# A change to a kernel

A Trainium2 kernel in Tile for eight cores. Each change is traced through the code before it is run; then its result is given, and at the end why.

## The inputs

From the reference program:

~~~python
kernel_name = 'mk_adaln_ffn_d1_seqx_r4_d07a2f'
~~~

The reference program's inputs, by name, type and shape, before any split over the cores:

~~~text
x: bfloat16 [64, 64, 1024]
cond_512: bfloat16 [64, 128]
L0_cond_weights: bfloat16 [4, 64, 64, 3]
L0_cond_biases: bfloat16 [4, 64]
L0_cond_mod_w: bfloat16 [4, 64, 128]
L0_cond_mod_b: bfloat16 [4, 64]
L0_ffn_W_up: bfloat16 [1024, 1024]
L0_ffn_gate_w: bfloat16 [4, 1024]
L0_ffn_expert_bias: bfloat16 [4]
L0_ffn_lora_A: bfloat16 [4, 8, 1024]
L0_ffn_lora_B: bfloat16 [4, 1024, 8]
~~~

## The kernel

This version passes the check below.

~~~python
import math
from concourse import mybir, bass
from concourse.masks import make_identity
from concourse.libnrt import (
    PhysicalAddress, get_dma_mask_from_physical, logical_to_physical_core_id)
F32 = mybir.dt.float32
BF = mybir.dt.bfloat16
H = mybir.dt.float16
U32 = mybir.dt.uint32
ALU = mybir.AluOpType
ACT = mybir.ActivationFunctionType
AX = mybir.AxisListType
B, C, L, NP = 8, 64, 1024, 4
SC = 1.0 / 24.0
EPS = 1e-8
CORES = ("core_a", "core_b", "hbm")
def input_shard_spec():
    return {"x": (CORES, None, None), "cond_512": (CORES, None)}
def kernel(tc, ins, outs):
    nc = tc.nc
    V, S, G, T, SP = nc.vector, nc.scalar, nc.gpsimd, nc.tensor, nc.sync
    x, cond = ins["x"], ins["cond_512"]
    w, bias = ins["L0_cond_weights"], ins["L0_cond_biases"]
    mw, mb = ins["L0_cond_mod_w"], ins["L0_cond_mod_b"]
    wup, gw = ins["L0_ffn_W_up"], ins["L0_ffn_gate_w"]
    eb, la, lb = ins["L0_ffn_expert_bias"], ins["L0_ffn_lora_A"], ins["L0_ffn_lora_B"]
    out = outs[0].rearrange("b t h -> (b t) h")
    with (
        tc.sbuf_pool(name="cst", bufs=1) as K,
        tc.sbuf_pool(name="wrk", bufs=2) as W,
        tc.psum_pool(name="psC", bufs=3) as PC,
        tc.psum_pool(name="psA", bufs=2) as PA,
        tc.psum_pool(name="psX", bufs=1) as PX,
        tc.psum_pool(name="psF", bufs=2) as PF,
        tc.manual_schedule(),
    ):
        lo, hi = slice(0, 64), slice(64, 128)
        half = (lo, hi)
        def bank():
            return PC.tile([128, 512], F32, name="pc")
        DUM = K.tile([1, 8], F32, name="DUM")
        V.memset(DUM[:], 1.0)
        WN = K.tile([128, 2, 64, 3], BF, name="WN")
        SP.dma_start(out=WN[lo], in_=w[0:2].rearrange("t o i k -> o t (i k)"))
        SP.dma_start(out=WN[hi], in_=w[2:4].rearrange("t o i k -> o t (i k)"))
        MW = K.tile([128, 2, 128], BF, name="MW")
        S.dma_start(out=MW[:], in_=mw.rearrange("l i d -> (l i) d").rearrange("(t p) d -> p t d", t=2))
        CN = K.tile([8, 128], BF, name="CN")
        S.dma_start(out=CN[:], in_=cond[:, :])
        S.sqrt(DUM[:], DUM[:])
        RB = K.tile([8, 64], BF, name="RB")
        G.dma_start(out=RB[0:4], in_=mb[:, :])
        G.dma_start(out=RB[4:8], in_=bias[:, :])
        XN = K.tile([128, NP, 1032], BF, name="XN")
        xv = x.rearrange("b c l -> (b c) l").rearrange("(p q) l -> q p l", p=NP)
        SP.dma_start(out=XN[:, 0, 4:1028], in_=xv[:, 0])
        SP.dma_start(out=XN[:, 1, 4:1028], in_=xv[:, 1])
        ZW = K.tile([128, 256], BF, name="ZW")
        V.memset(ZW[:], 0.0)
        XW = K.tile([64, 2, B, 8], BF, name="XW")
        V.memset(XW[:], 0.0)
        IB = K.tile([128, 128], BF, name="IB")
        make_identity(nc, IB[:])
        G.dma_start(out=XW[:, 0, :, 1:8], in_=x[:, :, 0:7].rearrange("b c l -> c b l"))
        G.dma_start(out=XW[:, 1, :, 0:7], in_=x[:, :, 1017:1024].rearrange("b c l -> c b l"))
        GAN = K.tile([36, 1024], BF, name="GAN")
        LBN = K.tile([128, 4, 8, 8], BF, name="LBN")
        EB = K.tile([1, 8], BF, name="EB")
        V.memset(EB[:], -3.0e38)
        WT = K.tile([128, 8, 1024], BF, name="WT")
        for k in range(8):
            SP.dma_start_transpose(out=WT[:, k, :], in_=wup[:, k * 128:(k + 1) * 128])
        SP.dma_start(out=XN[:, 2:4, 4:1028], in_=xv[:, 2:4])
        wps = PX.tile([128, 512], F32, name="px")
        def warm(n):
            for _ in range(n):
                T.matmul(wps[:, 0:256], ZW[:, 0:128], ZW[:], start=True, stop=True)
        ONE = K.tile([1, 128], BF, name="ONE")
        V.memset(ONE[:], 1.0)
        V.memset(XN[:, :, 0:4], 0.0)
        V.memset(XN[:, :, 1028:1032], 0.0)
        UU = [K.tile([128, 1032], H, name=f"UU{i}") for i in range(NP)]
        for t in UU:
            V.memset(t[:, 0:3], 0.0)
            V.memset(t[:, 1027:1032], 0.0)
        GAT = K.tile([128, 8, 40], BF, name="GAT")
        V.memset(GAT[:, :, 4:8], 0.0)
        AXT = [K.tile([128, 5, 64], H, name=f"AX{i}") for i in range(8)]
        for t in AXT:
            V.memset(t[:, 0:5:4], 0.0)
        ZMS = [K.tile([128, 128], H, name=f"ZM{i}") for i in range(2)]
        for t in ZMS:
            V.memset(t[:], 0.0)
        CA = K.tile([128, 6, 64], F32, name="CA")
        V.memset(CA[:, 3:6], 0.0)
        XFA = K.tile([128, 2, 64], BF, name="XFA")
        XFB = K.tile([128, 2, 64], BF, name="XFB")
        V.memset(XFA[:], 0.0)
        V.memset(XFB[:], 0.0)
        def win(name, P_, n, dt=H):
            v = n + 1
            s = 8 * v
            t = K.tile([P_, 2 * (s + 1) + 2], dt, name=name)
            V.memset(t[:], 0.0)
            wv = t[:, 1:1 + 2 * s].rearrange("p (w b v) -> p w b v", w=2, b=8)[:, :, :, 0:n - 1]
            rv = (t[:, 0:2 * (s + 1)].rearrange("p (w r) -> p w r", w=2)[:, :, 0:s]
                  .rearrange("p w (b v) -> p w b v", b=8)[:, :, :, 0:n])
            return wv, rv
        X1w, X1r = win("X1", 64, 7)
        Zw, Zr = win("Z", 128, 6)
        Yw, Yr = win("Y", 128, 5)
        IH = K.tile([128, 128], H, name="IH")
        V.tensor_copy(out=IH[:], in_=IB[:])
        I3 = K.tile([128, 128], BF, name="I3")
        V.tensor_scalar(out=I3[:], in0=IB[:], scalar1=3.0, scalar2=None, op0=ALU.mult)
        E = G
        def evec(name, op, a, b, P_=128, dt=F32):
            t = K.tile([P_, 8], dt, name=name)
            if op is None:
                E.tensor_copy(out=t[:], in_=a)
            elif isinstance(b, float):
                E.tensor_scalar(out=t[:], in0=a, scalar1=b, scalar2=None, op0=op)
            else:
                E.tensor_tensor(out=t[:], in0=a, in1=b, op=op)
            return t
        warm(13)
        IOT = K.tile([128, 4, 8], F32, name="IOT")
        G.iota(IOT[:], pattern=[[1, 4], [0, 8]], base=0, channel_multiplier=0,
               allow_small_or_imprecise_dtypes=True)
        C2 = K.tile([128, 2, 64], BF, name="C2")
        W2L = K.tile([64, 64], BF, name="W2L")
        G.tensor_copy(out=C2[lo], in_=WN[hi, 0, :, 1:3].rearrange("p i k -> p k i"))
        G.tensor_copy(out=C2[hi], in_=WN[hi, 0, :, 0:2].rearrange("p i k -> p k i"))
        G.tensor_copy(out=W2L[:], in_=WN[hi, 0, :, 0])
        G.dma_start(out=GAN[0:4], in_=gw[:, :])
        G.dma_start(out=GAN[4:36], in_=la.rearrange("e r h -> (e r) h"))
        SQ = K.tile([128, 2, 64, 3], BF, name="SQ")
        S.activation(out=SQ[:], in_=WN[:], func=ACT.Square)
        MT = K.tile([128, 4, 64], BF, name="MT")
        CT = K.tile([128, 8], BF, name="CT")
        p = bank()
        for t in range(2):
            T.matmul(p[:, t * 128:(t + 1) * 128], MW[:, t, :], IB[:], start=True, stop=True)
        V.tensor_copy(out=MT[:].rearrange("p l i -> p (l i)"), in_=p[:, 0:256])
        pc_ = PA.tile([128, 512], F32, name="pa")
        T.matmul(pc_[:, 0:8], CN[:], IB[0:8, 0:8], start=True, stop=True)
        V.tensor_copy(out=CT[:], in_=pc_[:, 0:8])
        p = bank()
        for t in range(2):
            for k in range(3):
                T.matmul(p[lo, t * 128:(t + 1) * 128], SQ[:, t, :, k], IB[:], start=k == 0, stop=k == 2)
        QT = K.tile([64, 2, 2, 64], BF, name="QT")
        S.copy(QT[:].rearrange("p t l o -> p (t l o)"), p[lo, 0:256])
        ptap = bank()
        def taps(us):
            for u in us:
                for k in range(3):
                    for r in range(2):
                        n = 2 * u + r
                        ks = [q for q in range(3) if 0 <= n - q <= 3]
                        if k in ks:
                            T.matmul(ptap[half[r], u * 128:(u + 1) * 128], WN[:, 1, :, k],
                                     (IB if n - k in (0, 3) else I3)[:], start=k == ks[0], stop=k == ks[-1],
                                     skip_group_check=True)
        wk = WN[:, 1].rearrange("p i k -> p k i")
        p = PA.tile([128, 512], F32, name="pa")
        pr_ = p[:, 0:64].rearrange("p (j b) -> p j b", j=8)
        sel = IB[0:8, 0:8].unsqueeze(2).broadcast_to([8, 8, 8])
        for r in half:
            T.matmul(pr_[r], RB[:], sel, start=True, stop=False, skip_group_check=True)
            for l in range(4):
                T.matmul(pr_[r, l], MT[:, l], CT[:], start=False, stop=l == 3, skip_group_check=True)
        SB = K.tile([128, 8, 8], F32, name="SB")
        V.tensor_copy(out=SB[:], in_=pr_)
        S2 = K.tile([64, 4, 8], BF, name="S2")
        V.tensor_tensor(out=S2[:], in0=SB[lo, 0:4], in1=SB[lo, 0:4], op=ALU.mult)
        pw_ = PA.tile([128, 512], F32, name="pa")
        for k in range(3):
            for r in half:
                T.matmul(pw_[r, k * 128:(k + 1) * 128], WN[:, 0, :, k], IB[:], start=True, stop=True)
        fsc = K.tile([128, NP], F32, name="fsc")
        for s in range(2):
            V.tensor_scalar(out=fsc[half[s]], in0=SB[half[s], 0, s::2], scalar1=SC, scalar2=None, op0=ALU.mult)
        XS = K.tile([64, 2, B, 8], H, name="XS")
        G.tensor_tensor(out=XS[:], in0=XW[:], in1=SB[lo, 0].unsqueeze(1).unsqueeze(3).broadcast_to([64, 2, 8, 8]),
                        op=ALU.mult)
        taps(range(3))
        WF = K.tile([128, 3, 2, 64], BF, name="WF")
        S.copy(WF[:].rearrange("p k l o -> p (k l o)"), pw_[:, 0:384])
        pd = bank()
        for l in range(4):
            for r in half:
                T.matmul(pd[r, l * 8:l * 8 + 8], QT[:, l % 2, l // 2], S2[:, l], start=True, stop=True)
        pv = ptap[:, 0:384].rearrange("p (u l o) -> p u l o", u=3, l=2)
        W1T = K.tile([128, 3, 64], H, name="W1T")
        W3T = K.tile([128, 3, 64], H, name="W3T")
        DM = K.tile([128, 4, 8], F32, name="DM")
        V.tensor_scalar(out=DM[:], in0=pd[:, 0:32].rearrange("p (a b) -> p a b", a=4),
                        scalar1=SC * SC, scalar2=EPS, op0=ALU.mult, op1=ALU.add)
        S.sqrt(DM[:], DM[:])
        S.copy(W3T[:], pv[:, :, 1])
        S.copy(W1T[:], pv[:, :, 0])
        W0S = [K.tile([128, 3, 64], H, name=f"W0S{pr}") for pr in range(NP)]
        def w0s(pr, eng):
            eng.tensor_scalar(out=W0S[pr][:], in0=WF[:, :, 0, :], scalar1=fsc[:, pr:pr + 1], scalar2=None,
                              op0=ALU.mult)
        w0s(0, V)
        V.reciprocal(DM[:, 2], DM[:, 2])
        def sb2(name, a, b, c, P_=128):
            t = K.tile([P_, 8], F32, name=name)
            V.scalar_tensor_tensor(out=t[:], in0=a, scalar=c, in1=b, op0=ALU.mult, op1=ALU.mult)
            return t
        asc = sb2("asc", DM[:, 2], SB[:, 3], 0.125)
        w0s(1, V)
        def ucol(pr, s):
            return half[s ^ (pr % 2)]
        def conv0(prs, h, bk=bank):
            pu = [bk() for _ in prs]
            for k in range(3):
                for pr, q in zip(prs, pu):
                    for s in range(2):
                        T.matmul(q[ucol(pr, s), :], W0S[pr][half[s], k, :],
                                 XN[half[s], pr, 512 * h + k + 3:512 * h + k + 515], start=k == 0, stop=k == 2)
            return pu
        def uevac(pr, h, pu, eng):
            dst = UU[pr][:, 3 + 512 * h:515 + 512 * h]
            (S.copy if eng is S else V.tensor_copy)(dst, pu[:])
        def comp_ax(pr):
            for i, b in enumerate((2 * pr, 2 * pr + 1)):
                if i:
                    S.mul(AXT[b][:, 1:4], W3T[:], asc[:, b:b + 1])
                else:
                    V.tensor_scalar(out=AXT[b][:, 1:4], in0=W3T[:], scalar1=asc[:, b:b + 1], scalar2=None,
                                    op0=ALU.mult)
        def comp_g(pr, bk):
            pgs = [bk() for _ in range(2)]
            for i, pg in enumerate(pgs):
                T.matmul(pg[:, 0:320], C2[:], AXT[2 * pr + i][:], start=True, stop=False, skip_group_check=True)
            for i, pg in enumerate(pgs):
                T.matmul(pg[lo, 128:320], WN[hi, 0, :, 2], AXT[2 * pr + i][hi, 1:4], start=False, stop=True,
                         skip_group_check=True)
                T.matmul(pg[hi, 0:192], W2L[:], AXT[2 * pr + i][lo, 1:4], start=False, stop=True,
                         skip_group_check=True)
            return pgs
        def comp_gs(pr, pgs):
            out_ = []
            for j, pg in enumerate(pgs):
                GS = W.tile([128, 5, 64], H, name=f"GS{j}")
                (S.mul if j else V.tensor_scalar_mul)(GS[:].rearrange("p t o -> p (t o)"), pg[:, 0:320],
                                                      gsc[:, 2 * pr + j:2 * pr + j + 1])
                out_.append(GS)
            return out_
        def comp_h(pr, GS, bk):
            ph = bk()
            for n, d in enumerate((0, -1, 1)):
                for s in range(2):
                    T.matmul(ph[ucol(pr, s), 64 * (d + 1):64 * (d + 6)], W1T[:, 1 - d], GS[s][:], start=n == 0,
                             stop=n == 2, skip_group_check=True)
            return ph
        HS = [K.tile([128, 7, 64], H, name=f"HS{pr}") for pr in range(NP)]
        def comp_hs(pr, ph, eng):
            (S.mul if eng is S else V.tensor_scalar_mul)(HS[pr][:].rearrange("p t o -> p (t o)"), ph[:, 0:448],
                                                         hsc[:, pr:pr + 1])
        def apply_mm(pr, us, po):
            for u in us:
                for s in range(2):
                    r = ucol(pr, s)
                    for h in range(2):
                        T.matmul(po[s][64 * h:64 * h + 64, :], HS[pr][r, u, :],
                                 UU[pr][r, u + 512 * h:u + 512 * h + 512], start=u == 0, stop=u == 6)
        pabank = lambda: PA.tile([128, 512], F32, name="pa")
        pfbank = lambda: PF.tile([128, 512], F32, name="pf")
        def bcast(ap, n):
            return ap.unsqueeze(1).unsqueeze(3).broadcast_to([ap.shape[0], 2, 8, n])
        def stage(P_, n, pw, ps, scale, bvec, wv, sout, fix=None):
            t = W.tile([P_, 2, 8, n], F32, name=f"wt{n}")
            V.tensor_tensor(out=t[:], in0=pw, in1=bcast(scale, n), op=ALU.mult)
            if sout is not None:
                u = W.tile([P_, 8], F32, name="wst")
                V.tensor_tensor(out=u[:], in0=ps, in1=scale, op=ALU.mult)
            if fix is not None:
                fix(t)
            if sout is not None:
                E.tensor_tensor(out=sout, in0=u[:], in1=bvec, op=ALU.add)
            E.tensor_tensor(out=wv, in0=t[:], in1=bcast(bvec, n), op=ALU.add)
        def wview(p, P_, n):
            return p[0:P_, 0:16 * n].rearrange("p (w b n) -> p w b n", w=2, b=8)
        warm(2)
        q0 = conv0((0, 1), 0)
        pL = PX.tile([128, 512], F32, name="px")
        pw0 = wview(pL, 64, 6)
        for k in range(3):
            T.matmul(pw0, WF[lo, k, 0], XS[:, :, :, k:k + 6], start=k == 0, stop=k == 2)
        comp_ax(0)
        V.reciprocal(DM[:, 0:2], DM[:, 0:2])
        g0 = comp_g(0, pabank)
        gsc = sb2("gsc", SB[:, 1], SB[:, 2], SC)
        E = V
        c1 = evec("c1", ALU.mult, SB[lo, 4], DM[lo, 1], 64)
        d01 = sb2("d01", DM[lo, 0], DM[lo, 1], SC, 64)
        E = G
        comp_ax(1)
        stage(64, 6, pw0, None, d01[:], c1[:], X1w, None)
        X1S = evec("X1S", None, c1[:], None, 64, H)
        hsc = K.tile([128, NP], F32, name="hsc")
        hs0 = sb2("hs0", DM[:, 0], DM[:, 1], SC / 4)
        for r, o in ((lo, 0), (hi, 1)):
            G.tensor_copy(out=hsc[r, 0:3:2], in_=hs0[r, o:o + 5:4])
            G.tensor_copy(out=hsc[r, 1:4:2], in_=hs0[r, 3 - o:8 - o:4])
        q1 = conv0((0, 1), 1, pfbank)
        uevac(0, 0, q0[0], S)
        GS0 = comp_gs(0, g0)
        g1 = comp_g(1, bank)
        uevac(1, 0, q0[1], V)
        uevac(0, 1, q1[0], S)
        V.tensor_copy(out=CA[:, 0:3], in_=wk)
        V.scalar_tensor_tensor(out=CA[:, 1:4], in0=wk, scalar=3.0, in1=CA[:, 1:4], op0=ALU.mult, op1=ALU.add)
        V.scalar_tensor_tensor(out=CA[:, 2:5], in0=wk, scalar=3.0, in1=CA[:, 2:5], op0=ALU.mult, op1=ALU.add)
        V.tensor_tensor(out=CA[:, 3:6], in0=wk, in1=CA[:, 3:6], op=ALU.add)
        CV = K.tile([128, 6, 64], H, name="CV")
        G.tensor_copy(out=CV[:], in_=CA[:])
        zb0 = evec("zb0", ALU.mult, SB[:, 5], 2.0)
        zb = evec("zb", ALU.mult, zb0[:], SB[:, 2])
        g4 = evec("g4", ALU.mult, gsc[:], 0.25)
        zq = evec("zq", ALU.mult, zb[:], 0.125)
        CF = K.tile([128, 2, 64], BF, name="CF")
        G.tensor_copy(out=CF[lo, 0], in_=WF[lo, 1, 1])
        G.tensor_copy(out=CF[lo, 1], in_=WF[lo, 0, 1])
        G.tensor_copy(out=CF[hi, 0], in_=WF[hi, 2, 1])
        G.tensor_copy(out=CF[hi, 1], in_=WF[hi, 1, 1])
        G.tensor_copy(out=XFA[hi, 0], in_=WF[hi, 0, 1])
        G.tensor_copy(out=XFB[lo, 1], in_=WF[lo, 2, 1])
        h0 = comp_h(0, GS0, pabank)
        uevac(1, 1, q1[1], V)
        comp_hs(0, h0, S)
        GS1 = comp_gs(1, g1)
        pL = PX.tile([128, 512], F32, name="px")
        pw, p2 = wview(pL, 128, 5), pL[:, 256:264]
        for d in range(3):
            T.matmul(pw, CV[lo, 4 - 2 * d:6 - 2 * d, :], X1r[:, :, :, d:d + 5], start=d == 0, stop=d == 2)
        for d in range(3):
            T.matmul(p2, CV[lo, 4 - 2 * d:6 - 2 * d, :], X1S[:], start=d == 0, stop=d == 2)
        def zfix(t):
            E.tensor_tensor(out=t[lo, 0, :, 0], in0=t[lo, 0, :, 0], in1=zq[lo], op=ALU.subtract)
            E.tensor_tensor(out=t[hi, 1, :, 4], in0=t[hi, 1, :, 4], in1=zq[hi], op=ALU.subtract)
        ZS = K.tile([128, 8], H, name="ZS")
        stage(128, 5, pw, p2, g4[:], zb[:], Zw, ZS[:], zfix)
        LBT = K.tile([128, 1024], BF, name="LBT")
        V.memset(LBT[:], 0.0)
        V.reciprocal(DM[:, 3], DM[:, 3])
        m3 = evec("m3", ALU.mult, asc[:], 8.0 * SC)
        b23 = evec("b23", ALU.mult, SB[:, 6], SB[:, 3])
        osc = evec("osc", ALU.mult, DM[:, 3], SC)
        e8 = evec("e8", ALU.mult, osc[:], 0.125)
        po = [pfbank() for _ in range(2)]
        apply_mm(0, range(0, 1), po)
        h1 = comp_h(1, GS1, bank)
        apply_mm(0, range(1, 3), po)
        comp_hs(1, h1, S)
        pL = PX.tile([128, 512], F32, name="px")
        pw, p2 = wview(pL, 128, 4), pL[:, 256:264]
        for n, (wt, o) in enumerate(((CF, 1), (XFA, 0), (XFB, 2))):
            T.matmul(pw, wt[:], Zr[:, :, :, o:o + 4], start=n == 0, stop=n == 2)
        for n, wt in enumerate((CF, XFA, XFB)):
            T.matmul(p2, wt[:], ZS[:], start=n == 0, stop=n == 2)
        YS = K.tile([128, 8], H, name="YS")
        stage(128, 4, pw, p2, m3[:], b23[:], Yw, YS[:])
        G.dma_start(out=LBN[:].rearrange("p e t r -> p e (t r)"), in_=lb.rearrange("e (p t) r -> p e (t r)", t=8))
        G.dma_start(out=EB[:, 0:4], in_=eb[:].unsqueeze(0))
        apply_mm(0, range(3, 7), po)
        p = PX.tile([128, 512], F32, name="px")
        for h in range(2):
            r = half[h]
            for t in range(3):
                T.matmul(p[r, 256:264], W3T[:, t], YS[:], start=t == 0, stop=t == 2)
            for t in range(3):
                T.matmul(p[r, 0:24].rearrange("p (b n) -> p b n", b=8), W3T[:, t], Yr[:, h, :, t:t + 3],
                         start=t == 0, stop=t == 2)
        E = V
        ob = K.tile([128, 8], F32, name="ob")
        V.tensor_tensor(out=ob[:], in0=p[:, 256:264], in1=e8[:], op=ALU.mult)
        ET = K.tile([128, 8, 3], F32, name="ET")
        b3 = lambda a: a.unsqueeze(2).broadcast_to([128, 8, 3])
        V.tensor_tensor(out=ET[:], in0=p[:, 0:24].rearrange("p (b n) -> p b n", b=8), in1=b3(e8[:]), op=ALU.mult)
        E.tensor_tensor(out=ob[:], in0=ob[:], in1=SB[:, 7], op=ALU.add)
        E.tensor_tensor(out=ET[:], in0=ET[:], in1=b3(SB[:, 7]), op=ALU.add)
        E = G
        LBP = K.tile([128, 8, 4, 8], BF, name="LBP")
        G.tensor_copy(out=LBP[:], in_=LBN[:].rearrange("p e t r -> p t e r"))
        w0s(2, G)
        w0s(3, G)
        cuts = (((0, 512), (512, 512)), ((0, 512), (512, 512)), ((0, 512), (512, 256), (768, 256)),
                ((0, 256), (512, 256), (256, 256), (768, 256)))
        chunks = [(pr, c0, n) for pr in range(NP) for c0, n in cuts[pr]]
        OB = [K.tile([128, n], BF, name=f"OB{c}") for c, (_, _, n) in enumerate(chunks)]
        def evac(pr, po):
            XC = W.tile([128, 2, 512], H, name="XC")
            b = 2 * pr
            S.activation(out=XC[:, 0], in_=po[0][:], func=ACT.Identity, bias=ob[:, b:b + 1], scale=osc[:, b:b + 1])
            V.tensor_scalar(out=XC[:, 1], in0=po[1][:], scalar1=osc[:, b + 1:b + 2], scalar2=ob[:, b + 1:b + 2],
                            op0=ALU.mult, op1=ALU.add)
            V.tensor_copy(out=XC[hi, :, 509:512], in_=ET[hi, b:b + 2])
            V.tensor_copy(out=XC[lo, :, 0:3], in_=ET[lo, b:b + 2])
            return XC
        def transp(XC):
            px = PX.tile([128, 2, 4, 128], H, name="px")
            XT = W.tile([128, 2, 4, 2, 64], H, name="XT")
            for s in range(2):
                for q in range(4):
                    T.transpose(px[:, s, q, :], XC[:, s, 128 * q:128 * q + 128], IH[:])
            pv_ = px[:].rearrange("p s q (h o) -> p h q s o", h=2)
            for h in range(2):
                (S.copy if h else V.tensor_copy)(XT[:, h], pv_[:, h])
            return XT
        def gate(pr, XT):
            pg = bank()
            for k in range(8):
                T.matmul(pg[:, 0:40], XT[:, k // 4, k % 4], GAT[:, k], start=k == 0, stop=False,
                         skip_group_check=True)
            T.matmul(pg[:, 0:8], ONE[:], EB[:], start=False, stop=True, skip_group_check=True)
            m8 = W.tile([128, 8], F32, name="m8")
            i8 = W.tile([128, 8], U32, name="i8")
            V.max(m8[:], pg[:, 0:8])
            V.max_index(i8[:], m8[:], pg[:, 0:8])
            ix = W.tile([128, 1], F32, name="ix")
            V.tensor_copy(out=ix[:], in_=i8[:, 0:1])
            ZM = ZMS[pr % 2]
            two = lambda a: a.unsqueeze(1).broadcast_to([128, 2, 32])
            V.scalar_tensor_tensor(out=ZM[:].rearrange("p (d z) -> p d z", d=2)[:, :, 0:32],
                                   in0=two(IOT[:].rearrange("p e r -> p (e r)")), scalar=ix[:],
                                   in1=two(pg[:, 8:40]), op0=ALU.is_equal, op1=ALU.mult)
            return ZM
        def ztr(ZM):
            pz = PC.tile([128, 128], H, name="pc")
            T.transpose(pz[:], ZM[:], IH[:])
            ZT = W.tile([128, 128], H, name="ZT")
            V.tensor_copy(out=ZT[:], in_=pz[:])
            return ZT
        def ffn(pf, XT, c, ks, first=True, last=False):
            _, c0, n = chunks[c]
            for k in ks:
                T.matmul(pf[:, 0:n], XT[:, k // 4, k % 4], WT[:, k, c0:c0 + n], start=first and k == 0,
                         stop=last and k == 7, skip_group_check=True)
        def rank_mm(pf, c, r, ZT, start):
            _, c0, n = chunks[c]
            T.matmul(pf[:, 0:n], ZT[r], LBT[r, c0:c0 + n], start=start, stop=not start, skip_group_check=True)
        def finish_chunk(c, pf):
            pr, c0, n = chunks[c]
            V.tensor_tensor(out=OB[c][:], in0=pf[:, 0:n], in1=XN[:, pr, 4 + c0:4 + c0 + n], op=ALU.add)
        def ranks(c, pf, ZT):
            pf2 = pfbank()
            rank_mm(pf, c, lo, ZT, False)
            rank_mm(pf2, c + 1, hi, ZT, True)
            finish_chunk(c, pf)
            return pf2
        XC = evac(0, po)
        comp_ax(2)
        comp_ax(3)
        po = [pabank() for _ in range(2)]
        apply_mm(1, range(0, 5), po)
        XT = transp(XC)
        apply_mm(1, range(5, 7), po)
        pgat = bank()
        for k in range(8):
            T.matmul(pgat[:, k * 36:(k + 1) * 36], GAN[:, k * 128:(k + 1) * 128], IB[0:36, 0:36],
                     start=True, stop=True)
        S.copy(GAT[:, :, 0:4], pgat[:, 0:288].rearrange("p (k n) -> p k n", k=8)[:, :, 0:4])
        S.copy(GAT[:, :, 8:40], pgat[:, 0:288].rearrange("p (k n) -> p k n", k=8)[:, :, 4:36])
        plb = bank()
        for t in range(4):
            for h in range(2):
                T.matmul(plb[64 * h:64 * h + 32, t * 128:(t + 1) * 128], LBP[:, h * 4 + t], IB[:],
                         start=True, stop=True)
        for d in range(2):
            for h in range(2):
                r = slice(64 * d, 64 * d + 32)
                S.copy(LBT[r].rearrange("p (q t) -> p t q", t=8)[:, 4 * h:4 * h + 4],
                       plb[64 * h:64 * h + 32, :].rearrange("p (t q) -> p t q", t=4))
        c = 0
        for pr in range(NP):
            ZM = gate(pr, XT)
            if pr == 0:
                XC = evac(1, po)
            pf = pfbank()
            if pr == 1:
                ffn(pf, XT, c, range(0, 3))
                q = conv0((2, 3), 1)
                uevac(2, 1, q[0], S)
                uevac(3, 1, q[1], V)
                ffn(pf, XT, c, range(3, 5))
            else:
                ffn(pf, XT, c, range(0, 5) if pr < 3 else range(8))
            ZT = ztr(ZM)
            if pr < 3:
                ffn(pf, XT, c, range(5, 8))
            if pr == 1:
                h3 = comp_h(3, GS3, bank)
                comp_hs(3, h3, S)
            pf2 = ranks(c, pf, ZT)
            if pr == 3:
                ffn(pf2, XT, c + 1, range(8), False, True)
                finish_chunk(c + 1, pf2)
                pf = pfbank()
                ffn(pf, XT, c + 2, range(8))
                pf2 = ranks(c + 2, pf, ZT)
                ffn(pf2, XT, c + 3, range(8), False, True)
                finish_chunk(c + 3, pf2)
                break
            if pr == 0:
                g2 = comp_g(2, bank)
                GS2 = comp_gs(2, g2)
            else:
                po = [pabank() for _ in range(2)]
                apply_mm(pr + 1, range(7), po)
                XC = evac(pr + 1, po)
            if pr == 2:
                ffn(pf2, XT, c + 1, range(8), False, True)
                finish_chunk(c + 1, pf2)
                pf = pfbank()
                rank_mm(pf, c + 2, hi, ZT, True)
                ffn(pf, XT, c + 2, range(0, 2), False)
                XTn = transp(XC)
                ffn(pf, XT, c + 2, range(2, 8), False, True)
                finish_chunk(c + 2, pf)
            else:
                ffn(pf2, XT, c + 1, range(0, 5), False)
                XTn = transp(XC)
                if pr == 0:
                    h2 = comp_h(2, GS2, bank)
                    comp_hs(2, h2, S)
                ffn(pf2, XT, c + 1, range(5, 8), False, True)
                if pr == 0:
                    g3 = comp_g(3, bank)
                    GS3 = comp_gs(3, g3)
                finish_chunk(c + 1, pf2)
            if pr == 0:
                q = conv0((2, 3), 0)
                uevac(2, 0, q[0], S)
                uevac(3, 0, q[1], V)
            c += len(cuts[pr])
            XT = XTn
        LD = [K.tile([128, 7, n], BF, name=f"LD{c}") for c, (_, _, n) in enumerate(chunks)]
        ov = out.rearrange("(r p t) h -> p t r h", r=8, p=NP)
        with tc.collective(replica_groups=[list(range(8))], shared_outs=[t[:] for t in LD],
                           sems=len(chunks)) as cc:
            for arm in tc.SwitchCoreId([mybir.EngineType.Pool, mybir.EngineType.SP]):
                rank = arm.logical % 8
                base = arm.logical - rank
                phys = [logical_to_physical_core_id(base + q, arm.node_id_4 & 1, trn_type="TRN2") for q in range(8)]
                if rank:
                    pa = PhysicalAddress.from_phys(phys[0])
                    mask = get_dma_mask_from_physical(arm.pa.phys, phys[0])
                    for c in range(len(chunks)):
                        cc.remote_dma(LD[c][:, rank - 1, :], OB[c][:], remote_sem=cc.sems[c],
                                      pid=pa.pnc, routing_id=pa.rid, dma_engine_mask=mask)
                else:
                    cc.wait_entry_barrier(synchronizes=[t[:] for t in LD])
                    n_inc = sum(bin(get_dma_mask_from_physical(q, phys[0])).count("1") for q in phys[1:])
                    for c, (pr, c0, n) in enumerate(chunks):
                        cs = slice(c0, c0 + n)
                        G.dma_start(out=ov[pr, :, 0, cs], in_=OB[c][:])
                        cc.wait_inc(cc.sems[c], n_inc, acquire=[LD[c][:]])
                        SP.dma_start(out=ov[pr, :, 1:8, cs], in_=LD[c][:])
~~~

## The check

Each version is built for the chip and then run in the instruction-level simulator with its race detector on. The run must end, and the outputs must be finite and agree with the reference within bounds. A version can fail by a data race, a semaphore race, a deadlock, NaN or inf, wrong values, a read of memory that it has not written, or a refusal by the build. The simulator fills memory that was never written with NaN and refuses most reads of bytes that still belong to an earlier tile. Tile gives a tile its slot at its first write; tiles of one tag take their slots in the order in which the code first writes them, while other ready work may be reordered; a deadlock over slots is found when the kernel is built. The race detector takes semaphore waits and drains, with what follows from them, as order. Queue order serves between TensorE's matmuls and transposes, except in the row-tile case below; on another engine it does not order a compute instruction's write after an earlier compute instruction's read, whatever the distance. It also counts as data races, when nothing orders them, two engines on one PSUM bank and 32-partition quadrant, reads included; two matmuls from different row tiles of one tiling mode into one bank and quadrant; and two Pool instructions in which different Q7 cores both read or both write the same 16 partitions, the cores being counted from each operand's start partition. A wait on an engine's compute instruction covers its earlier compute instructions. Most reads of SBUF or PSUM bytes last written under another tensor's name are refused, padding included.

## Change 1, to the kernel above

~~~diff
--- before.py
+++ after.py
@@ -145,12 +145,15 @@
         pc_ = PA.tile([128, 512], F32, name="pa")
         T.matmul(pc_[:, 0:8], CN[:], IB[0:8, 0:8], start=True, stop=True)
         V.tensor_copy(out=CT[:], in_=pc_[:, 0:8])
+        wk = WN[:, 1].rearrange("p i k -> p k i")
+        V.tensor_copy(out=CA[:, 0:3], in_=wk)
+        warm(2)
         p = bank()
-        for t in range(2):
-            for k in range(3):
-                T.matmul(p[lo, t * 128:(t + 1) * 128], SQ[:, t, :, k], IB[:], start=k == 0, stop=k == 2)
-        QT = K.tile([64, 2, 2, 64], BF, name="QT")
-        S.copy(QT[:].rearrange("p t l o -> p (t l o)"), p[lo, 0:256])
+        for k in range(3):
+            for t in range(2):
+                T.matmul(p[half[t], 0:128], SQ[:, t, :, k], IB[:], start=k == 0, stop=k == 2, skip_group_check=True)
+        QT = K.tile([128, 2, 64], BF, name="QT")
+        S.copy(QT[:].rearrange("p l o -> p (l o)"), p[:, 0:128])
         ptap = bank()
         def taps(us):
             for u in us:
@@ -162,25 +165,30 @@
                             T.matmul(ptap[half[r], u * 128:(u + 1) * 128], WN[:, 1, :, k],
                                      (IB if n - k in (0, 3) else I3)[:], start=k == ks[0], stop=k == ks[-1],
                                      skip_group_check=True)
-        wk = WN[:, 1].rearrange("p i k -> p k i")
+        V.scalar_tensor_tensor(out=CA[:, 1:4], in0=wk, scalar=3.0, in1=CA[:, 1:4], op0=ALU.mult, op1=ALU.add)
         p = PA.tile([128, 512], F32, name="pa")
         pr_ = p[:, 0:64].rearrange("p (j b) -> p j b", j=8)
         sel = IB[0:8, 0:8].unsqueeze(2).broadcast_to([8, 8, 8])
         for r in half:
             T.matmul(pr_[r], RB[:], sel, start=True, stop=False, skip_group_check=True)
-            for l in range(4):
+        for l in range(4):
+            for r in half:
                 T.matmul(pr_[r, l], MT[:, l], CT[:], start=False, stop=l == 3, skip_group_check=True)
         SB = K.tile([128, 8, 8], F32, name="SB")
         V.tensor_copy(out=SB[:], in_=pr_)
-        S2 = K.tile([64, 4, 8], BF, name="S2")
-        V.tensor_tensor(out=S2[:], in0=SB[lo, 0:4], in1=SB[lo, 0:4], op=ALU.mult)
+        S2 = K.tile([128, 4, 8], BF, name="S2")
+        V.tensor_tensor(out=S2[:], in0=SB[:, 0:4], in1=SB[:, 0:4], op=ALU.mult)
         pw_ = PA.tile([128, 512], F32, name="pa")
         for k in range(3):
             for r in half:
-                T.matmul(pw_[r, k * 128:(k + 1) * 128], WN[:, 0, :, k], IB[:], start=True, stop=True)
+                T.matmul(pw_[r, (2 - k) * 128:(3 - k) * 128], WN[:, 0, :, k], IB[:], start=True, stop=True)
         fsc = K.tile([128, NP], F32, name="fsc")
         for s in range(2):
             V.tensor_scalar(out=fsc[half[s]], in0=SB[half[s], 0, s::2], scalar1=SC, scalar2=None, op0=ALU.mult)
+        V.scalar_tensor_tensor(out=CA[:, 2:5], in0=wk, scalar=3.0, in1=CA[:, 2:5], op0=ALU.mult, op1=ALU.add)
+        V.tensor_tensor(out=CA[:, 3:6], in0=wk, in1=CA[:, 3:6], op=ALU.add)
+        CV = K.tile([128, 6, 64], H, name="CV")
+        G.tensor_copy(out=CV[:], in_=CA[:])
         XS = K.tile([64, 2, B, 8], H, name="XS")
         G.tensor_tensor(out=XS[:], in0=XW[:], in1=SB[lo, 0].unsqueeze(1).unsqueeze(3).broadcast_to([64, 2, 8, 8]),
                         op=ALU.mult)
@@ -188,9 +196,9 @@
         WF = K.tile([128, 3, 2, 64], BF, name="WF")
         S.copy(WF[:].rearrange("p k l o -> p (k l o)"), pw_[:, 0:384])
         pd = bank()
-        for l in range(4):
+        for l in (2, 1, 0, 3):
             for r in half:
-                T.matmul(pd[r, l * 8:l * 8 + 8], QT[:, l % 2, l // 2], S2[:, l], start=True, stop=True)
+                T.matmul(pd[r, l * 8:l * 8 + 8], QT[half[l % 2], l // 2], S2[half[l % 2], l], start=True, stop=True)
         pv = ptap[:, 0:384].rearrange("p (u l o) -> p u l o", u=3, l=2)
         W1T = K.tile([128, 3, 64], H, name="W1T")
         W3T = K.tile([128, 3, 64], H, name="W3T")
@@ -205,13 +213,17 @@
             eng.tensor_scalar(out=W0S[pr][:], in0=WF[:, :, 0, :], scalar1=fsc[:, pr:pr + 1], scalar2=None,
                               op0=ALU.mult)
         w0s(0, V)
+        w0s(1, V)
         V.reciprocal(DM[:, 2], DM[:, 2])
         def sb2(name, a, b, c, P_=128):
             t = K.tile([P_, 8], F32, name=name)
             V.scalar_tensor_tensor(out=t[:], in0=a, scalar=c, in1=b, op0=ALU.mult, op1=ALU.mult)
             return t
+        zb0 = evec("zb0", ALU.mult, SB[:, 5], 2.0)
+        zb = evec("zb", ALU.mult, zb0[:], SB[:, 2])
+        zq = evec("zq", ALU.mult, zb[:], 0.125)
+        b23 = evec("b23", ALU.mult, SB[:, 6], SB[:, 3])
         asc = sb2("asc", DM[:, 2], SB[:, 3], 0.125)
-        w0s(1, V)
         def ucol(pr, s):
             return half[s ^ (pr % 2)]
         def conv0(prs, h, bk=bank):
@@ -219,7 +231,7 @@
             for k in range(3):
                 for pr, q in zip(prs, pu):
                     for s in range(2):
-                        T.matmul(q[ucol(pr, s), :], W0S[pr][half[s], k, :],
+                        T.matmul(q[ucol(pr, s), :], W0S[pr][half[s], 2 - k, :],
                                  XN[half[s], pr, 512 * h + k + 3:512 * h + k + 515], start=k == 0, stop=k == 2)
             return pu
         def uevac(pr, h, pu, eng):
@@ -290,7 +302,7 @@
         pL = PX.tile([128, 512], F32, name="px")
         pw0 = wview(pL, 64, 6)
         for k in range(3):
-            T.matmul(pw0, WF[lo, k, 0], XS[:, :, :, k:k + 6], start=k == 0, stop=k == 2)
+            T.matmul(pw0, WF[lo, 2 - k, 0], XS[:, :, :, k:k + 6], start=k == 0, stop=k == 2)
         comp_ax(0)
         V.reciprocal(DM[:, 0:2], DM[:, 0:2])
         g0 = comp_g(0, pabank)
@@ -313,23 +325,12 @@
         g1 = comp_g(1, bank)
         uevac(1, 0, q0[1], V)
         uevac(0, 1, q1[0], S)
-        V.tensor_copy(out=CA[:, 0:3], in_=wk)
-        V.scalar_tensor_tensor(out=CA[:, 1:4], in0=wk, scalar=3.0, in1=CA[:, 1:4], op0=ALU.mult, op1=ALU.add)
-        V.scalar_tensor_tensor(out=CA[:, 2:5], in0=wk, scalar=3.0, in1=CA[:, 2:5], op0=ALU.mult, op1=ALU.add)
-        V.tensor_tensor(out=CA[:, 3:6], in0=wk, in1=CA[:, 3:6], op=ALU.add)
-        CV = K.tile([128, 6, 64], H, name="CV")
-        G.tensor_copy(out=CV[:], in_=CA[:])
-        zb0 = evec("zb0", ALU.mult, SB[:, 5], 2.0)
-        zb = evec("zb", ALU.mult, zb0[:], SB[:, 2])
         g4 = evec("g4", ALU.mult, gsc[:], 0.25)
-        zq = evec("zq", ALU.mult, zb[:], 0.125)
         CF = K.tile([128, 2, 64], BF, name="CF")
-        G.tensor_copy(out=CF[lo, 0], in_=WF[lo, 1, 1])
-        G.tensor_copy(out=CF[lo, 1], in_=WF[lo, 0, 1])
-        G.tensor_copy(out=CF[hi, 0], in_=WF[hi, 2, 1])
-        G.tensor_copy(out=CF[hi, 1], in_=WF[hi, 1, 1])
-        G.tensor_copy(out=XFA[hi, 0], in_=WF[hi, 0, 1])
-        G.tensor_copy(out=XFB[lo, 1], in_=WF[lo, 2, 1])
+        G.tensor_copy(out=CF[lo], in_=WF[lo, 1:3, 1])
+        G.tensor_copy(out=CF[hi], in_=WF[hi, 0:2, 1])
+        G.tensor_copy(out=XFA[hi, 0], in_=WF[hi, 2, 1])
+        G.tensor_copy(out=XFB[lo, 1], in_=WF[lo, 0, 1])
         h0 = comp_h(0, GS0, pabank)
         uevac(1, 1, q1[1], V)
         comp_hs(0, h0, S)
@@ -349,7 +350,6 @@
         V.memset(LBT[:], 0.0)
         V.reciprocal(DM[:, 3], DM[:, 3])
         m3 = evec("m3", ALU.mult, asc[:], 8.0 * SC)
-        b23 = evec("b23", ALU.mult, SB[:, 6], SB[:, 3])
         osc = evec("osc", ALU.mult, DM[:, 3], SC)
         e8 = evec("e8", ALU.mult, osc[:], 0.125)
         po = [pfbank() for _ in range(2)]
@@ -376,6 +376,12 @@
             for t in range(3):
                 T.matmul(p[r, 0:24].rearrange("p (b n) -> p b n", b=8), W3T[:, t], Yr[:, h, :, t:t + 3],
                          start=t == 0, stop=t == 2)
+        pgat = bank()
+        for k in range(8):
+            T.matmul(pgat[:, k * 36:(k + 1) * 36], GAN[:, k * 128:(k + 1) * 128], IB[0:36, 0:36],
+                     start=True, stop=True)
+        S.copy(GAT[:, :, 0:4], pgat[:, 0:288].rearrange("p (k n) -> p k n", k=8)[:, :, 0:4])
+        S.copy(GAT[:, :, 8:40], pgat[:, 0:288].rearrange("p (k n) -> p k n", k=8)[:, :, 4:36])
         E = V
         ob = K.tile([128, 8], F32, name="ob")
         V.tensor_tensor(out=ob[:], in0=p[:, 256:264], in1=e8[:], op=ALU.mult)
@@ -460,12 +466,6 @@
         apply_mm(1, range(0, 5), po)
         XT = transp(XC)
         apply_mm(1, range(5, 7), po)
-        pgat = bank()
-        for k in range(8):
-            T.matmul(pgat[:, k * 36:(k + 1) * 36], GAN[:, k * 128:(k + 1) * 128], IB[0:36, 0:36],
-                     start=True, stop=True)
-        S.copy(GAT[:, :, 0:4], pgat[:, 0:288].rearrange("p (k n) -> p k n", k=8)[:, :, 0:4])
-        S.copy(GAT[:, :, 8:40], pgat[:, 0:288].rearrange("p (k n) -> p k n", k=8)[:, :, 4:36])
         plb = bank()
         for t in range(4):
             for h in range(2):
~~~

### Trace

1. Hunks in order.
- CA/QT hunk: `wk` and the first CA copy move up, `warm(2)` is added on `wps`, the square sums go to `p[half[t], 0:128]`, and QT becomes [128,2,64].
- SB hunk: one CA step moves up, the `l`/`r` loops on `pr_` are swapped, S2 grows to 128 partitions, `pw_` slots are reversed, and the rest of CA and CV moves up.
- `pd` hunk: order (2,1,0,3), operands `QT[half[l % 2], l // 2]` and `S2[half[l % 2], l]`.
- `w0s(1, V)`, zb0, zb, zq and b23 move up.
- WF readers (conv0, pw0, CF, XFA, XFB) are re-indexed; the old CA/CV block is removed.
- `pgat` and the GAT copies (tag pc) move ahead of `ob`.

2. CA chain. `V.memset(CA[:, 3:6], 0.0)` stands far earlier, and the copy fills 0:3. The steps then run over 1:4, 2:5 and 3:6, in the old order and all on Vector. Each step reads columns that are already written: 1:4 reads column 3 as zero, 2:5 reads 3 and 4, 3:6 reads 3, 4 and 5. Tile tracks these as RAW and WAW and places the semaphores. `wk` is a view of WN, loaded by the first two DMAs. CV is written on Pool from CA, with all 128 partitions on both sides, so each Q7 core keeps its own 16. Its reader `CV[lo, 4 - 2 * d:6 - 2 * d, :]` stays later. The values are the same.

3. `warm(2)`: does `wps` still own its slot? Its tag px has one buffer, and the next px tile is `pL`, first written by the pw0 matmuls after the later `warm(2)`. The added call comes before that, so `wps` is live. ZW is zeroed.

4. Square sums. For k=0, t=0 the matmul takes `SQ[:, 0, :, 0]` (K=128, M=64) into partitions 0-63, and t=1 into 64-127. `start` is true at k=0 for each. The Trainium skill's PSUM page puts the bit clearing at bank × written quadrants, so the t=1 start clears quadrants 2 and 3 only and the t=0 sums survive the interleaving. The last trip, k=2, closes both. All operands use 128 rows, so there is no row-tile question here. `S.copy(..., p[:, 0:128])` reads only written columns on all partitions.

Values: WN[lo] holds w[0:2] and WN[hi] holds w[2:4], so l = 2·(column half) + t. Old `QT[:, l % 2, l // 2]` becomes partition half l%2 and index l//2. These match.

5. S2 and `pr_`. `pr_[r]` is filled for both halves with the same RB and MT, so SB[hi] equals SB[lo], and S2 squares all 128 partitions in one Vector op. Swapped loops: RB starts lo, then hi; the MT matmuls follow in queue order, with 128 rows each. Per quadrant the order RB, l=0..3 is unchanged. Nothing differs in value.

6. `pd`: does the changed operand keep one row tile per bank and quadrant? The line is `T.matmul(pd[r, l * 8:l * 8 + 8], QT[half[l % 2], l // 2], S2[half[l % 2], l], start=True, stop=True)`. By hand:
- l=2, r=lo: rows 0-63, output partitions 0-63, columns 16:24.
- l=2, r=hi: rows 0-63, output 64-127, columns 16:24.
- l=1, r=lo: rows 64-127, output 0-63, columns 8:16.
- l=1, r=hi: rows 64-127, output 64-127.
- l=0: rows 0-63 again, columns 0:8, both halves.
- l=3: rows 64-127, columns 24:32, both halves.

Every one is a 64×64 tile, that is, one tiling mode. Tiles (0,0) and (64,0) both write quadrants 0 and 1 of the single bank `pd`; tiles (0,64) and (64,64) both write quadrants 2 and 3. Disjoint columns do not help, since the collision rule goes by bank × quadrant.

7. Does anything order them? The l=2 matmuls already need QT from Scalar and S2 from Vector. l=1 reads the same tiles, so it brings no new wait, and nothing else stands between them on TensorE. Queue order serves between TensorE instructions except across row tiles. The Trainium skill's PSUM page says two TensorE writes from different row tiles of one mode into one bank and quadrant raise a collision, and that software must synchronise them. Tile gives only queue order for two TensorE instructions. The order (2,1,0,3) alternates lo, hi, lo, hi, so it leaves three adjacent conflicts in each half. Before the change all four used `QT[:, ...]` on partitions 0-63, one row tile. The question stays open to the end: it is a race.

8. Do the other 64-row writers share this? conv0 ties row `half[s]` to column `ucol(pr, s)`, one row tile per output half. apply_mm ties row `ucol(pr, s)` to bank `po[s]`. pw0 uses `WF[lo, ...]` only. None is changed in that respect.

9. WF reversal. `pw_` slot 2-k holds tap k, so `WF[:, j]` is tap 2-j. conv0 and pw0 read 2-k, which is tap k. `CF[lo] = WF[lo, 1:3, 1]` gives taps 1, 0, as before. `CF[hi] = WF[hi, 0:2, 1]` gives taps 2, 1, as before. XFA from index 2 is tap 0; XFB from index 0 is tap 2. All agree.

10. Moved evecs. At that place `E = G`; SB is complete, and `zb`, `zq` and `b23` depend on SB only, so no unwritten byte is read. W0S[1] needs WF and fsc, both written earlier.

11. `pgat`. The pc sequence stays h1's bank, pgat, plb, so the slot order is unchanged. GAN is loaded by Pool DMAs issued much earlier. GAT columns 4:8 were zeroed at the start and columns 0:4 and 8:40 are copied here, ahead of `gate`. The Scalar copies wait on TensorE only, and TensorE does not wait on evac before them; no cycle.

12. Weighing. The value changes and moved blocks are consistent, and no space or slot trouble appears. The one fault is in `pd`: row tiles 0 and 64 write the same bank and quadrants with no wait between, on every schedule, since the matmuls are adjacent in the queue. The forecast is a data race of the PSUM bank kind, met early, at the demodulation sums.

Verdict before the run: it fails with a data race (chance of passing: 4 in 100).

### Result

The version failed with a data race.

~~~text
concourse.bass_interp.WorkerRaceCondition: Worker process crashed during simulation: 1 (exit code 1), 2 (exit code 1), 3 (exit code 1), 4 (exit code 1), 5 (exit code 1), 6 (exit code 1), 7 (exit code 1), 8 (exit code 1)
Worker 1 raised bass_rust.PsumBankConflict: PSUM bank conflict (core 0): PE WRITE(pc_302) and the earlier PE WRITE(pc_302) both use PSUM bank 0, partitions 0-31, and nothing orders them: the earlier instruction is PE instruction #106 and engine PE is only synchronized with PE instructions through #68. PSUM collision: two Tensor Engine matmuls from different row tiles (stationary operands at SBUF partitions 0 and 64, tiling mode 64x64) write the same PSUM bank quadrant (partitions 0-63 and 0-63) without ordering. The PE array runs different row tiles of one tiling mode concurrently; on trn2 thi [cut]
Prior Instruction I-303 :  PE Matmult wait:S[DVE_88]>=40 out=[dt.float32@pc_302_set+16:[[512, 64], [1, 8]]] in=[dt.bfloat16@S2_270_set+16:[[32, 64], [1, 8]], dt.bfloat16@QT_253_set+64:[[128, 64], [1, 64]]] start_tensor_calc=True stop_tensor_calc=True tile_size=(64, 64) tile_position=(0, 0) ldweights=False  layer=timed_kernel
Current Instruction I-305 :  PE Matmult out=[dt.float32@pc_302_set+8:[[512, 64], [1, 8]]] in=[dt.bfloat16@S2_270_set+2056:[[32, 64], [1, 8]], dt.bfloat16@QT_253_set+8192:[[128, 64], [1, 64]]] start_tensor_calc=True stop_tensor_calc=True tile_size=(64, 64) tile_position=(64, 0) ldweights=False  layer=timed_kernel
Prior Instruction Traceback:
File "kernel.py", line 201, in kernel
T.matmul(pd[r, l * 8:l * 8 + 8], QT[half[l % 2], l // 2], S2[half[l % 2], l], start=True, stop=True)
Current Instruction Traceback:
File "kernel.py", 
~~~

## Trying a fix

Steps 6 and 7 found this. I-303 (l=2, QT partitions 0-63, tile position (0, 0)) and I-305 (l=1, partitions 64-127, position (64, 0)) both write pc_302, bank 0, unordered: #106 against synchronisation through #68. Each row tile needs its own bank; psF is still idle there.

~~~diff
--- before.py
+++ after.py
@@ -196,14 +196,16 @@
         WF = K.tile([128, 3, 2, 64], BF, name="WF")
         S.copy(WF[:].rearrange("p k l o -> p (k l o)"), pw_[:, 0:384])
-        pd = bank()
+        pd = (bank(), PF.tile([128, 512], F32, name="pf"))
         for l in (2, 1, 0, 3):
             for r in half:
-                T.matmul(pd[r, l * 8:l * 8 + 8], QT[half[l % 2], l // 2], S2[half[l % 2], l], start=True, stop=True)
+                T.matmul(pd[l % 2][r, l * 8:l * 8 + 8], QT[half[l % 2], l // 2], S2[half[l % 2], l],
+                         start=True, stop=True)
         pv = ptap[:, 0:384].rearrange("p (u l o) -> p u l o", u=3, l=2)
         W1T = K.tile([128, 3, 64], H, name="W1T")
         W3T = K.tile([128, 3, 64], H, name="W3T")
         DM = K.tile([128, 4, 8], F32, name="DM")
-        V.tensor_scalar(out=DM[:], in0=pd[:, 0:32].rearrange("p (a b) -> p a b", a=4),
-                        scalar1=SC * SC, scalar2=EPS, op0=ALU.mult, op1=ALU.add)
+        for t in range(2):
+            V.tensor_scalar(out=DM[:, t::2], in0=pd[t][:, 0:32].rearrange("p (a b) -> p a b", a=4)[:, t::2],
+                            scalar1=SC * SC, scalar2=EPS, op0=ALU.mult, op1=ALU.add)
         S.sqrt(DM[:], DM[:])
         S.copy(W3T[:], pv[:, :, 1])
~~~

Even l now uses row tile 0 in the psC bank and odd l row tile 64 in a psF bank, so no bank holds both. Vector reads only written columns: 0:8 and 16:24, then 8:16 and 24:32. The pools still total eight banks, and the pf slot is released by that read before q1 may need it. A second fault among the moved blocks, hidden by the early stop, is the main risk; the trace and a recount find none. Chance of passing: 88 in 100.

The patched version passed the check.

The run confirms the cure in the simulator; the patched version was not run on a chip. Even and odd `l` now write different banks, so the two row tiles need no wait between them, and the stacked `QT` and the order `(2, 1, 0, 3)` stay. What it costs: the read of the sums becomes two Vector ops, and `q1[1]`, the third tile of psF, must wait for the odd bank's read. The try says that each row tile needs its own bank; that is one way, and the rule is also met by separate quadrants of one bank or by a wait between the matmuls.

## Why change 1 failed

The rule that decides the case is in the message and on the PSUM page of the Trainium skill: different row tiles of one tiling mode may not write one bank and quadrant unordered. Before the change `QT` had 64 partitions, so all eight matmuls into `pd` used row tile 0 and queue order was enough. A chip would be harmed too (not run): that page records error 1004 at 4 or more fp32 columns per matmul, and these write 8.

The trace in hindsight. The forecast before the run was right, and steps 6 and 7 decided it: the trace listed the row tiles and output halves, then found no wait between l=2 and l=1. Recounted, there are three adjacent changes of row tile in each output half, as step 7 says. The tap indices of step 9 and the `QT` halves of step 4 agree with the code.

Step 12's "on every schedule" fits the printed queue order, though one run shows only one schedule. The result settles the doubt whether Tile adds a wait between the two matmuls: it did not. The changes that steps 2 to 5 and 8 to 11 examine stand untouched in the patched version, which passed as a whole; no run tested them one by one.

To carry over. When a change splits the operands over partition halves so that matmuls use different row tiles of one tiling mode, check that the row tiles write different PSUM banks or different quadrants, or that a wait or an explicit drain orders them; disjoint columns and TensorE queue order do not separate them.
